# A change to a kernel

A Trainium2 kernel in raw Bass. Each change is traced through the code before it is run; then its result is given, and at the end why.

## The inputs

From the reference program:

~~~python
kernel_name = 'mk_seq_postln_d1_jaxref_r8_07f90b'
~~~

The reference program's inputs, by name, type and shape:

~~~text
L0_attn_x: float32 [16, 256, 128]
L0_attn_Wq: float32 [128, 128]
L0_attn_Wk: float32 [128, 128]
L0_attn_Wv: float32 [128, 128]
L0_attn_Wo: float32 [128, 128]
L0_attn_W_gamma: float32 [2, 64]
L0_attn_b_gamma: float32 [2, 64]
L0_attn_W_lambda: float32 [2, 64]
L0_attn_b_lambda: float32 [2, 64]
L0_ffn_w_gate: float32 [352, 128]
L0_ffn_w_up: float32 [352, 128]
L0_ffn_w_down: float32 [128, 352]
~~~

## The kernel

This version passes the check below. Parts that the changes do not touch are left out, as marked.

~~~python
from contextlib import ExitStack
import concourse.bass as bass
from concourse import mybir
ALU = mybir.AluOpType
ACT = mybir.ActivationFunctionType
AX = mybir.AxisListType
F32 = mybir.dt.float32
I32 = mybir.dt.int32
P = 128
BATCH, T, D = 16, 256, 128
H, DK = 2, 64
FF = 352
BLK = 16
TILES = BATCH * T // P
GT = 4
GW = GT * P
GROUPS = TILES // GT
SEQ = GW // T
PT = 2
PAIRS = TILES // PT
CH = [(0, P), (P, P), (2 * P, FF - 2 * P)]
FB = FF // BLK
DB = D // BLK
HW = PT * FF
NW = HW + PT * D
HB = HW // BLK
NB = NW // BLK
LN_EPS = 1e-5
NORM_MAX = 1e12
LOG_GAIN = 2.0 ** 20
LOG_FLOOR = 2.0 ** -62
EXP_BITS = 0x7F800000
ROUND_GAIN = 1.5 * 2.0 ** 22
SIXTH = (1.0 + 2.0 ** -22) / 6.0
SCALE_MIN = 1e-12
MID = P // 2 - 1
MARKS = 2 * GT
CUM_MAX = 76.0
SPAN_MAX = 64.0
PAIR_MAX = 75.0
GATE_MAX = 10.0
def postln_block(nc, xT_d, x_d, wqkv_d, wo_d, gates_d, wg_d, wu_d, wd_d, const_d, out_d):
    ctx = ExitStack()
    with ctx:
        def sb(name, shape, dt=F32):
            return ctx.enter_context(nc.sbuf_tensor(name, shape, dt))
        def sem(name):
            return ctx.enter_context(nc.semaphore(name))
# ... lines 49 to 58 left out
        neg_gain = sb("neg_gain", [P, 1])
        gain = sb("gain", [P, 1])
# ... lines 61 to 117 left out
        block_max = sb("block_max", [P, NB])
        block_scale = sb("block_scale", [P, 2, NB])
        block_inv = sb("block_inv", [P, NB])
        b_norm = sb("b_norm", [P, 2, NW])
        b_magic = sb("b_magic", [P, 2, NW])
        b_over = sb("b_over", [P, NW])
        b_sum = sb("b_sum", [P, 2, NW])
        b_exp = b_sum
        b_round = sb("b_round", [P, 2, NW])
        b_q = sb("b_q", [P, 2, NW])
        xqT = sb("xqT", [P, 2, PT, P])
        silu = sb("silu", [P, 2, PT, FF])
        hidden = sb("hidden", [P, PT * FF])
        hqT = sb("hqT", [P, 2, 3, PT, P])
        res2 = sb("res2", [P, 2, PT, P])
        stats2 = sb("stats2", [P, PT, 6])
# ... lines 134 to 138 left out
        ps = ctx.enter_context(nc.psum_tensor("ps", [P, 8, 512], F32))
# ... lines 140 to 145 left out
        ps_g, ps_up = ps[:, 0:2, 0:FF], ps[:, 2:4, 0:FF]
        ps_ht = ps[:, 4:6, :]
        ps_xt = ps[:, 6, 0:PT * P]
        ps_dn = ps[:, 7, 0:PT * P]
        names = """loaded_w loaded_wo loaded_c loaded_x0 loaded_x1 loaded_xr loaded_xtok loaded_ffn pads setup
            k_proj q_proj v_proj k_summed scored u_turned y_summed o_proj
            q_copied k_squared ss_logged k_rnormed lam_exp gam_exp inv_logged rho_done fall_done grow_done
            anchored crossed u_copied
            k_normed plus_one inv_done cum_done centred tailed gapped written u_grown u_moved v_copied masked y_done
            res_done stat_done agg_done eps_added rstd_done shifted x1_done
            w_amax w_sc w_pd w_iv w_nrm w_ex w_cc w_sum w_rnd w_qd w_turned w_copied
            x_turned x_copied gate_up siluted hidden amaxed scaled padded inverted
            normed exp_cut over_one magic summed rounded quantised h_turned h_copied down
            res2_done stat2_done agg2_done eps2_added rstd2_done shift2_done normed2
            stored_a stored_b
            marked spanned reached gate_reached judged counted far_known
            slow_x slow_proj slow_sq slow_ss slow_log slow_rn slow_kn slow_exp slow_plus slow_inv slow_rho
            slow_wr slow_zero slow_sel slow_rows slow_in slow_state slow_prod slow_sum slow_y slow_out
            slow_res slow_stat slow_agg slow_eps slow_pow slow_shift slow_x1""".split()
        S = {n: sem(n) for n in names}
        first_run = {}
        def after(eng, name, count):
            if isinstance(count, int) and count <= 0:
                return
            eng.wait_ge(S[name], count + first_run.get(name, 0))
        def cols(buf, p):
            return buf[:, p, :]
        def blocks(ap):
            return ap.rearrange("p (b k) -> p b k", k=BLK)
        def over_blocks(scales):
            n = scales.shape[-1]
            return scales.unsqueeze(2).to_broadcast([P, n, BLK])
        def all_steps(eng, step, step2):
            for j in range(4):
                step(j, j % 2, j // 2)
            with eng.Fori(2, GROUPS // 2) as i:
                step(2 * i, 0, i)
                step(2 * i + 1, 1, i)
            step2(0, 0, 0)
            step(GROUPS + 0, 0, GROUPS // 2)
            step2(1, 1, 0)
            step(GROUPS + 1, 1, GROUPS // 2)
            ffn_steps(eng, step2, 2)
        def live(j, lag):
            return not isinstance(j, int) or lag <= j < GROUPS + lag
        def ffn_steps(eng, step, first=0):
            for j in range(first, 10):
                step(j, j % 2, j // 2)
            with eng.Fori(5, PAIRS // 2) as i:
                step(2 * i, 0, i)
                step(2 * i + 1, 1, i)
            for j in range(PAIRS, PAIRS + 7):
                step(j, j % 2, j // 2)
        def live2(j, lag):
            return not isinstance(j, int) or lag <= j < PAIRS + lag
        def batch(j):
            return (0 if live2(j, 3) else HW), (NW if live2(j, 0) else HW)
        def second_run(eng, step):
            first_run.update({"x_turned": PAIRS, "x_copied": PAIRS, "gate_up": 2 * PAIRS, "siluted": PAIRS,
                              "hidden": PAIRS, "amaxed": 2 * PAIRS, "scaled": PAIRS + 3, "padded": PAIRS + 3,
                              "inverted": PAIRS + 3, "normed": 2 * PAIRS, "exp_cut": PAIRS + 3,
                              "over_one": PAIRS + 3, "magic": PAIRS + 3, "summed": PAIRS + 3, "rounded": PAIRS + 3,
                              "quantised": PAIRS + 3, "h_turned": PAIRS, "h_copied": 2 * PAIRS, "down": PAIRS,
                              "res2_done": PAIRS, "stat2_done": PAIRS, "agg2_done": PAIRS, "eps2_added": PAIRS,
                              "rstd2_done": PAIRS, "shift2_done": PAIRS, "normed2": PAIRS,
                              "stored_a": 8 * PAIRS, "stored_b": 8 * PAIRS})
            ffn_steps(eng, step)
            first_run.clear()
        def if_too_far(eng):
            eng.wait_ge(S["far_known"], 1)
            return eng.If(eng.value_load(too_far[0:1, 0:1]) > 0)
        def rounding(j):
            return not isinstance(j, int) or 0 <= j < PAIRS + 3
        w_flat, wq_flat, wt_flat, wc_flat = (w[:, :, :].rearrange("p c k -> p (c k)") for w in (w_raw, w_q, w_t, w_c))
        block = ctx.enter_context(nc.Block())
        @block.sync
        def _(sp):
            sp.dma_start(wqkv[:, :, :], wqkv_d).then_inc(S["loaded_w"], 16)
            sp.dma_start(xT[:, 0, :], xT_d[:, 0:GW]).then_inc(S["loaded_x0"], 16)
            sp.dma_start(consts[:, :, :], const_d).then_inc(S["loaded_c"], 16)
            sp.dma_start(gates[:, :], gates_d).then_inc(S["loaded_w"], 16)
            sp.dma_start(xT[:, 1, :], xT_d[:, GW:2 * GW]).then_inc(S["loaded_x1"], 16)
            sp.dma_start(w_raw[:, 0:2, :], wg_d[0:2 * P, :].rearrange("(c p) k -> p c k", p=P)).then_inc(S["loaded_ffn"], 16)
            sp.dma_start(w_raw[:, 3:5, :], wu_d[0:2 * P, :].rearrange("(c p) k -> p c k", p=P)).then_inc(S["loaded_ffn"], 16)
            sp.wait_ge(S["pads"], 1)
            sp.dma_start(w_raw[0:CH[2][1], 2, :], wg_d[2 * P:FF, :]).then_inc(S["loaded_ffn"], 16)
            sp.dma_start(w_raw[0:CH[2][1], 5, :], wu_d[2 * P:FF, :]).then_inc(S["loaded_ffn"], 16)
            sp.dma_start(w_raw[:, 6:9, :].rearrange("p c k -> p (c k)")[:, 0:FF], wd_d).then_inc(S["loaded_ffn"], 16)
            sp.dma_start(xT[:, 2:GROUPS, :].rearrange("p g t -> p (g t)"), xT_d[:, 2 * GW:]).then_inc(S["loaded_xr"], 16)
            sp.dma_start(wo[:, :], wo_d).then_inc(S["loaded_wo"], 16)
            sp.dma_start(x[:, :, :], x_d.rearrange("(t p) d -> p t d", p=P)).then_inc(S["loaded_xtok"], 16)
            def step(j, p, i):
                if not live2(j, 7):
                    return
                g = j - 7
                after(sp, "normed2", g + 1)
                dst = out_d[bass.ts(g, PT * P), :].rearrange("(t p) d -> p t d", p=P)
                sp.dma_start(dst, y_out[:, p ^ 1]).then_inc(S[("stored_a", "stored_b")[p ^ 1]], 16)
            ffn_steps(sp, step)
            sp.wait_ge(S["stored_a"], 8 * PAIRS)
            sp.wait_ge(S["stored_b"], 8 * PAIRS)
            with if_too_far(sp):
                sp.dma_start(x[:, :, :], x_d.rearrange("(t p) d -> p t d", p=P)).then_inc(S["slow_x"], 16)
                second_run(sp, step)
                sp.wait_ge(S["stored_a"], 16 * PAIRS)
                sp.wait_ge(S["stored_b"], 16 * PAIRS)
        @block.tensor
        def _(pe):
            pe.wait_ge(S["loaded_w"], 32)
            pe.wait_ge(S["loaded_c"], 16)
            def scores(g, p, s):
                after(pe, "v_copied", g + 1)
                after(pe, "q_copied", g + 1)
                for hd in range(H):
                    n, rows = H * s + hd, slice(DK * hd, DK * hd + DK)
                    after(pe, "crossed", 4 * (g - 1) + n + 1)
                    pe.matmul(ps_a[n][:, 0:2 * P], v_sb[rows, p, s * T:s * T + P],
                              q_sb[rows, p, s * T:(s + 1) * T], start=True, stop=True)
                for hd in range(H):
                    n, rows = H * s + hd, slice(DK * hd, DK * hd + DK)
                    pe.matmul(ps_a[n][:, 2 * P:3 * P], v_sb[rows, p, s * T + P:(s + 1) * T],
                              q_sb[rows, p, s * T + P:(s + 1) * T], start=True, stop=True).then_inc(S["scored"], 1)
# ... lines 268 to 340 left out
            def step2(j, p, i):
# ... lines 342 to 347 left out
                if isinstance(j, int) and j == 5:
                    pe.wait_ge(S["res_done"], GROUPS)
                    pe.wait_ge(S["w_copied"], 3)
                if live2(j, 2):
                    g = j - 2
                    after(pe, "quantised", g + 1)
                    after(pe, "x_copied", g)
                    for t in range(PT):
                        mm = pe.transpose(ps_xt[:, t * P:(t + 1) * P], b_q[:, p, HW + t * P:HW + (t + 1) * P], ident)
                    mm.then_inc(S["x_turned"], 1)
                if live2(j, 5):
                    g = j - 5
                    after(pe, "quantised", g + 4)
                    after(pe, "h_copied", 2 * g)
                    for c, (at, rows) in enumerate(CH):
                        for t in range(PT):
                            mm = pe.transpose(ps_ht[0:rows, c // 2, (2 * (c % 2) + t) * P:(2 * (c % 2) + t + 1) * P],
                                              b_q[:, p, t * FF + at:t * FF + at + rows], ident)
                    mm.then_inc(S["h_turned"], 1)
                if live2(j, 2):
                    g = j - 2
                    after(pe, "x_copied", g + 1)
                    after(pe, "siluted", g)
                    for t in range(PT):
                        mm = pe.matmul(ps_g[:, t, :], xqT[:, p, t, :], wgT[:, :], start=True, stop=True)
# ... lines 373 to 377 left out
                if isinstance(j, int) and j == PAIRS + 2 and not first_run:
                    pe.wait_ge(S["judged"], 1)
                    pe.wait_ge(S["x_copied"], PAIRS)
                    pe.matmul(ps_xt[0:1, 0:1], far[:, :], ones[:, 0:1], start=True, stop=True).then_inc(S["counted"], 1)
                if live2(j, 5):
# ... lines 383 to 385 left out
                    for t in range(PT):
# ... lines 387 to 389 left out
                        mm = pe.matmul(ps_dn[:, t * P:(t + 1) * P], ident,
                                       x1[:, bass.ds(PT * g + t, 1), :].rearrange("p t d -> p (t d)"),
                                       start=False, stop=True, skip_group_check=True)
                    mm.then_inc(S["down"], 1)
            all_steps(pe, step, step2)
            with if_too_far(pe):
# ... lines 396 to 417 left out
        def _(act):
# ... lines 419 to 421 left out
            def cross(g, p, units):
                for n in units:
                    after(act, "masked", 4 * g + n + 1)
                    nc.scalar.copy(a_sb[:, p, n, 1, :], ps_a[n][:, P:2 * P]).then_inc(S["crossed"], 1)
            def step(j, p, i):
                o = p ^ 1
                if live(j, 1):
# ... lines 429 to 431 left out
                    nc.scalar.activation(e_lam[:, :], cols(kn, o), ACT.Exp, scale=gates[:, 0:1],
                                         bias=gates[:, 1:2]).then_inc(S["lam_exp"], 1)
                    after(act, "inv_done", g)
                    nc.scalar.activation(e_gam[:, :], cols(kn, o), ACT.Exp, scale=neg_gates[:, 2:3],
                                         bias=neg_gates[:, 3:4]).then_inc(S["gam_exp"], 1)
                if live(j, 2):
                    g = j - 2
                    after(act, "y_done", g - 1)
                    nc.scalar.activation(cols(fall, p), cent[:, :], ACT.Exp, scale=-1.0,
                                         bias=zero[:, 0:1]).then_inc(S["fall_done"], 1)
                if live(j, 1):
                    g = j - 1
# ... lines 444 to 446 left out
                if live(j, 1):
                    g = j - 1
                    after(act, "inv_done", g + 1)
                    after(act, "cum_done", g)
                    nc.scalar.activation(log_inv[:, :], inv_rho[:, :], ACT.Ln, bias=zero[:, 0:1]).then_inc(S["inv_logged"], 1)
                if live(j, 0):
                    after(act, "k_proj", j + 1)
                    after(act, "k_summed", j)
                    nc.scalar.activation(k_sq[:, :], ps_k, ACT.Square).then_inc(S["k_squared"], 1)
                if live(j, 1):
# ... lines 457 to 459 left out
                    nc.scalar.activation(rho[:, :], log_inv[:, :], ACT.Exp, scale=-1.0,
                                         bias=zero[:, 0:1]).then_inc(S["rho_done"], 1)
                    after(act, "centred", g + 1)
                    after(act, "u_grown", g)
                    nc.scalar.activation(grow[:, :], cent[:, :], ACT.Exp, bias=zero[:, 0:1]).then_inc(S["grow_done"], 1)
                    after(act, "gapped", g + 1)
                    after(act, "u_moved", g)
                    nc.scalar.activation(anchor[:, :], gap[:, :], ACT.Exp, bias=zero[:, 0:1]).then_inc(S["anchored"], 1)
                    after(act, "y_summed", g - 1)
                    cross(g, o, (0, 1))
                if live(j, 0):
                    g = j
                    after(act, "k_summed", g + 1)
                    nc.scalar.activation(ss_log[:, :], ps_ss, ACT.Ln, scale=LOG_GAIN,
                                         bias=log_floor[:, 0:1]).then_inc(S["ss_logged"], 1)
                    after(act, "ss_logged", g + 1)
                    after(act, "k_normed", g)
                    nc.scalar.activation(k_rn[:, :], ss_log[:, :], ACT.Exp, scale=-0.5,
                                         bias=norm_bias[:, 0:1]).then_inc(S["k_rnormed"], 1)
                if live(j, 1):
                    cross(j - 1, o, (2, 3))
# ... lines 481 to 493 left out
            def step2(j, p, i):
# ... lines 495 to 500 left out
                if live2(j, 5):
                    g = j - 5
                    after(act, "h_turned", g + 1)
                    after(act, "down", g - 1)
                    nc.scalar.copy(hqT[:, o, 0:2].rearrange("p c t k -> p (c t k)"), ps_ht[:, 0, :]).then_inc(S["h_copied"], 1)
                    rows = CH[2][1]
                    nc.scalar.copy(hqT[0:rows, o, 2].rearrange("p t k -> p (t k)"),
                                   ps_ht[0:rows, 1, 0:PT * P]).then_inc(S["h_copied"], 1)
                if live2(j, 7):
                    g = j - 7
                    after(act, "shift2_done", g + 1)
                    after(act, ("stored_a", "stored_b")[o], 16 * (i - 4 + p))
                    for t in range(PT):
                        last = nc.scalar.activation(y_out[:, o, t, :], res2[:, o, t, :], ACT.Identity,
                                                    scale=rstd2[:, o, t:t + 1], bias=shift2[:, o, t:t + 1])
                    last.then_inc(S["normed2"], 1)
                if live2(j, 2):
                    g = j - 2
                    after(act, "gate_up", 2 * g + 1)
                    after(act, "hidden", g - 1)
                    nc.scalar.activation(silu[:, p], ps_g, ACT.Silu).then_inc(S["siluted"], 1)
                if live2(j, 5):
                    g = j - 5
                    after(act, "down", g + 1)
                    after(act, "normed2", g - 1)
                    nc.scalar.copy(res2[:, o].rearrange("p t d -> p (t d)"), ps_dn).then_inc(S["res2_done"], 1)
                if rounding(j):
                    lo, hi = batch(j)
                    after(act, "exp_cut", j + 1)
                    after(act, "rounded", j - 1)
                    nc.scalar.activation(b_over[:, lo:hi], b_exp[:, p, lo:hi], ACT.Relu, scale=ROUND_GAIN,
                                         bias=neg_gain[:, 0:1]).then_inc(S["over_one"], 1)
                    after(act, "over_one", j + 1)
                    nc.scalar.activation(b_magic[:, p, lo:hi], b_over[:, lo:hi], ACT.Identity,
                                         bias=gain[:, 0:1]).then_inc(S["magic"], 1)
            all_steps(act, step, step2)
            with if_too_far(act):
                nc.scalar.preload_act_table_set("natural_log_exp_and_others")
                with act.Fori(0, GROUPS) as g:
                    act.wait_ge(S["slow_proj"], g + 1)
                    nc.scalar.copy(q_sb[:, 0, :], ps[:, 1, :])
                    nc.scalar.copy(v_sb[:, 0, :], ps[:, 2, :])
                    nc.scalar.activation(k_sq[:, :], ps[:, 0, :], ACT.Square).then_inc(S["slow_sq"], 1)
                    act.wait_ge(S["slow_ss"], g + 1)
                    nc.scalar.activation(ss_log[:, :], ps[:, 3, :], ACT.Ln, scale=LOG_GAIN,
                                         bias=log_floor[:, 0:1]).then_inc(S["slow_log"], 1)
                    act.wait_ge(S["slow_log"], g + 1)
                    nc.scalar.activation(k_rn[:, :], ss_log[:, :], ACT.Exp, scale=-0.5,
                                         bias=norm_bias[:, 0:1]).then_inc(S["slow_rn"], 1)
                    act.wait_ge(S["slow_kn"], g + 1)
                    nc.scalar.activation(e_lam[:, :], kn[:, 0, :], ACT.Exp, scale=gates[:, 0:1], bias=gates[:, 1:2])
                    nc.scalar.activation(e_gam[:, :], kn[:, 0, :], ACT.Exp, scale=neg_gates[:, 2:3],
                                         bias=neg_gates[:, 3:4]).then_inc(S["slow_exp"], 1)
                act.wait_ge(S["slow_x1"], GROUPS + 1)
                second_run(act, step2)
        @block.vector
        def _(dve):
# ... lines 558 to 577 left out
            def weight_scales():
                dve.wait_ge(S["loaded_ffn"], 80)
                v.tensor_reduce(w_pad[:, :], blocks(w_flat), AX.X, ALU.max, apply_absolute_value=True).then_inc(S["w_amax"], 1)
                dve.wait_ge(S["w_amax"], 1)
                v.tensor_scalar(w_scale[:, :], w_pad[:, :], 1.0 / 6.0, SCALE_MIN, ALU.mult, ALU.max).then_inc(S["w_sc"], 1)
                v.tensor_scalar(w_pad[:, :], w_pad[:, :], SIXTH, SCALE_MIN, ALU.mult, ALU.max).then_inc(S["w_pd"], 1)
                dve.wait_ge(S["w_pd"], 1)
                v.reciprocal(w_inv[:, :], w_pad[:, :]).then_inc(S["w_iv"], 1)
            def weight_magic():
                dve.wait_ge(S["w_nrm"], 1)
                v.tensor_scalar(wt_flat.bitcast(I32), w_flat.bitcast(I32), EXP_BITS, None, ALU.bitwise_and).then_inc(S["w_ex"], 1)
                dve.wait_ge(S["w_ex"], 1)
                v.tensor_scalar(wc_flat, wt_flat, ROUND_GAIN, ROUND_GAIN, ALU.mult, ALU.max).then_inc(S["w_cc"], 1)
            def judge_reach():
                dve.wait_ge(S["marked"], GROUPS)
# ... lines 593 to 596 left out
                v.tensor_tensor(s3[:, :, 1], m3[:, :, 1], m3[:, :, 0], ALU.subtract).then_inc(S["spanned"], 1)
                v.tensor_reduce(reach[:, 1:2], m3[:, :, 1], AX.X, ALU.max).then_inc(S["reached"], 1)
                dve.wait_ge(S["spanned"], 1)
                v.tensor_reduce(reach[:, 0:1], spans[:, :], AX.X, ALU.max).then_inc(S["reached"], 1)
                s4 = spans[:, :].rearrange("p (s h) -> p s h", h=4)
                v.tensor_tensor(m4[:, :, 0], s4[:, :, 1], s4[:, :, 2], ALU.add).then_inc(S["spanned"], 1)
                dve.wait_ge(S["spanned"], 2)
                v.tensor_reduce(reach[:, 2:3], m4[:, :, 0], AX.X, ALU.max).then_inc(S["reached"], 1)
                v.tensor_tensor(abs_gates[:, :], gates[:, :], neg_gates[:, :], ALU.max).then_inc(S["gate_reached"], 1)
                dve.wait_ge(S["gate_reached"], 1)
                v.tensor_tensor(gate_reach[:, 0:1], abs_gates[:, 0:1], gates[:, 1:2], ALU.add)
                v.tensor_tensor(gate_reach[:, 1:2], abs_gates[:, 2:3], gates[:, 3:4], ALU.subtract).then_inc(S["gate_reached"], 1)
                dve.wait_ge(S["gate_reached"], 2)
                v.tensor_reduce(reach[:, 3:4], gate_reach[:, :], AX.X, ALU.max).then_inc(S["reached"], 1)
                dve.wait_ge(S["reached"], 4)
                v.tensor_tensor(reach[:, :], reach[:, :], reach_gain[:, :], ALU.mult).then_inc(S["reached"], 1)
                dve.wait_ge(S["reached"], 5)
                v.tensor_reduce(far[:, :], reach[:, :], AX.X, ALU.max).then_inc(S["reached"], 1)
                dve.wait_ge(S["reached"], 6)
                v.tensor_scalar(far[:, :], far[:, :], SPAN_MAX, None, ALU.is_gt).then_inc(S["judged"], 1)
            def mask(g, p, units):
                for n in units:
                    after(dve, "scored", 4 * g + n + 1)
                    pair = ps_a[n].rearrange("p (b t) -> p b t", b=3)[:, 0:3:2, :]
                    v.tensor_tensor(a_sb[:, p, n, 0:3:2, :], pair, causal.unsqueeze(1).to_broadcast([P, 2, P]),
                                    ALU.mult).then_inc(S["masked"], 1)
            def step(j, p, i):
# ... lines 624 to 643 left out
                if live(j, 1):
# ... lines 645 to 664 left out
                    v.scalar_tensor_tensor(out=wr[:, :], in0=rho[:, :], scalar=-1.0, in1=cols(kn, o),
                                           op0=ALU.add, op1=ALU.mult).then_inc(S["written"], 1)
                if live(j, 1):
                    after(dve, "y_summed", j - 2)
                    mask(j - 1, o, (0, 1))
                if live(j, 2):
# ... lines 671 to 674 left out
                    v.tensor_tensor(res[:, p].rearrange("p t d -> p (t d)"),
                                    x[:, bass.ts(g, GT), :].rearrange("p t d -> p (t d)"), ps_o,
                                    ALU.add).then_inc(S["res_done"], 1)
                if live(j, 1):
                    mask(j - 1, o, (2, 3))
# ... lines 680 to 686 left out
                if live(j, 2):
                    g = j - 2
                    after(dve, "res_done", g + 1)
                    for t in range(GT):
                        st = v.bn_stats(stats[:, t, :], res[:, p, t, :])
                    st.then_inc(S["stat_done"], 1)
                    after(dve, "stat_done", g + 1)
                    after(dve, "shifted", g - 1)
                if live(j, 1):
                    v.tensor_copy(marks[:, bass.ts(j - 1, MARKS)], cum[:, MID:GW:P // 2]).then_inc(S["marked"], 1)
                if live(j, 2):
                    for t in range(GT):
                        st = v.bn_aggr(mv[:, p, t, :], stats[:, t, :])
                    st.then_inc(S["agg_done"], 1)
                if isinstance(j, int) and j == 0:
                    weight_scales()
                if isinstance(j, int) and j == 1:
                    weight_magic()
            def step2(j, p, i):
# ... lines 706 to 708 left out
                if isinstance(j, int) and j == 7:
                    dve.wait_ge(S["x1_done"], GROUPS)
                if live2(j, 3):
                    g = j - 3
                    after(dve, "siluted", g + 1)
                    after(dve, "gate_up", 2 * (g + 1))
                    v.tensor_tensor(hidden[:, :].rearrange("p (t f) -> p t f", t=PT), silu[:, o], ps_up,
                                    ALU.mult).then_inc(S["hidden"], 1)
                if live2(j, 0):
                    src = x1[:, bass.ts(j, PT), :].rearrange("p t d -> p (t d)")
                    v.tensor_reduce(block_max[:, HB:NB], blocks(src), AX.X, ALU.max,
                                    apply_absolute_value=True).then_inc(S["amaxed"], 1)
                if live2(j, 6):
                    g = j - 6
                    after(dve, "res2_done", g + 1)
                    for t in range(PT):
                        st = v.bn_stats(stats2[:, t, :], res2[:, p, t, :])
                    st.then_inc(S["stat2_done"], 1)
                if live2(j, 3):
                    after(dve, "hidden", j - 2)
                    v.tensor_reduce(block_max[:, 0:HB], blocks(hidden[:, :]), AX.X, ALU.max,
                                    apply_absolute_value=True).then_inc(S["amaxed"], 1)
                if isinstance(j, int) and j == PAIRS and not first_run:
                    judge_reach()
                if isinstance(j, int) and j == PAIRS + 3 and not first_run:
                    dve.wait_ge(S["counted"], 1)
                    v.tensor_scalar(too_far[:, :], ps_xt[0:1, 0:1], 0.5, None, ALU.is_gt).then_inc(S["far_known"], 1)
                if rounding(j):
                    b = j
                    lo, hi = batch(b)
                    bl, bh = lo // BLK, hi // BLK
                    done = b + 1 if isinstance(b, int) and b < 3 else 2 * b - 1
                    if isinstance(b, int) and b >= PAIRS:
                        done = 2 * PAIRS - 3 + (b - PAIRS + 1)
                    if live2(j, 6):
                        after(dve, "stat2_done", j - 5)
                        after(dve, "shift2_done", j - 7)
                    after(dve, "amaxed", done)
                    after(dve, "quantised", b - 1)
                    v.tensor_scalar(block_scale[:, p, bl:bh], block_max[:, bl:bh], 1.0 / 6.0, SCALE_MIN,
                                    ALU.mult, ALU.max).then_inc(S["scaled"], 1)
                    v.tensor_scalar(block_max[:, bl:bh], block_max[:, bl:bh], SIXTH, SCALE_MIN,
                                    ALU.mult, ALU.max).then_inc(S["padded"], 1)
                if live2(j, 6):
                    g = j - 6
                    if isinstance(j, int) and not rounding(j):
                        after(dve, "stat2_done", g + 1)
                        after(dve, "shift2_done", g - 1)
                    for t in range(PT):
                        st = v.bn_aggr(mv2[:, p, t, :], stats2[:, t, :])
                    st.then_inc(S["agg2_done"], 1)
                if rounding(j):
                    after(dve, "padded", b + 1)
                    v.reciprocal(block_inv[:, bl:bh], block_max[:, bl:bh]).then_inc(S["inverted"], 1)
                    after(dve, "inverted", b + 1)
                    after(dve, "summed", b - 1)
                    if live2(j, 3):
                        v.tensor_tensor(blocks(b_norm[:, p, 0:HW]), blocks(hidden[:, :]),
                                        over_blocks(block_inv[:, 0:HB]), ALU.mult).then_inc(S["normed"], 1)
                    if live2(j, 0):
                        v.tensor_tensor(blocks(b_norm[:, p, HW:NW]), blocks(src),
                                        over_blocks(block_inv[:, HB:NB]), ALU.mult).then_inc(S["normed"], 1)
                if rounding(j - 1):
                    b = j - 1
                    lo, hi = batch(b)
                    after(dve, "summed", b + 1)
                    after(dve, "quantised", b - 1)
                    v.tensor_tensor(b_round[:, o, lo:hi], b_sum[:, o, lo:hi], b_magic[:, o, lo:hi],
                                    ALU.subtract).then_inc(S["rounded"], 1)
                if rounding(j):
                    b = j
                    lo, hi = batch(b)
                    after(dve, "normed", done)
                    v.tensor_scalar(b_exp[:, p, lo:hi].bitcast(I32), b_norm[:, p, lo:hi].bitcast(I32), EXP_BITS, None,
                                    ALU.bitwise_and).then_inc(S["exp_cut"], 1)
                if live2(j, 6):
                    g = j - 6
                    after(dve, "rstd2_done", g + 1)
                    after(dve, "normed2", g - 1)
                    v.scalar_tensor_tensor(out=shift2[:, p, :], in0=mv2[:, p, :, 0], scalar=-1.0, in1=rstd2[:, p, :],
                                           op0=ALU.mult, op1=ALU.mult).then_inc(S["shift2_done"], 1)
            all_steps(dve, step, step2)
            with if_too_far(dve):
                v.memset(one_plus[:, :], 0.0).then_inc(S["slow_prod"], 1)
                with dve.Fori(0, GROUPS) as g:
                    dve.wait_ge(S["slow_rn"], g + 1)
                    v.scalar_tensor_tensor(out=kn[:, 0, :], in0=k_rn[:, :], scalar=NORM_MAX, in1=ps[:, 0, :],
                                           op0=ALU.min, op1=ALU.mult).then_inc(S["slow_kn"], 1)
                    dve.wait_ge(S["slow_exp"], g + 1)
                    v.tensor_scalar(one_plus[:, :], e_lam[:, :], 1.0, None, ALU.add).then_inc(S["slow_plus"], 1)
                    dve.wait_ge(S["slow_plus"], g + 1)
                    v.scalar_tensor_tensor(out=inv_rho[:, :], in0=e_gam[:, :], scalar=1.0, in1=one_plus[:, :],
                                           op0=ALU.add, op1=ALU.mult).then_inc(S["slow_inv"], 1)
                    dve.wait_ge(S["slow_inv"], g + 1)
                    v.reciprocal(rho[:, :], inv_rho[:, :]).then_inc(S["slow_rho"], 1)
                    dve.wait_ge(S["slow_rho"], g + 1)
                    v.scalar_tensor_tensor(out=wr[:, :], in0=rho[:, :], scalar=-1.0, in1=kn[:, 0, :],
                                           op0=ALU.add, op1=ALU.mult).then_inc(S["slow_wr"], 1)
                    dve.wait_ge(S["slow_wr"], g + 1)
                    v.memset(y_sum[:, :], 0.0).then_inc(S["slow_sum"], 1)
                    with dve.Fori(0, DK) as n:
# ... lines 810 to 819 left out
                        dve.wait_ge(S["slow_sum"], g * (DK + 1) + n + 1)
                        v.tensor_tensor(y_sum[:, :], y_sum[:, :], cent[:, :], ALU.add).then_inc(S["slow_sum"], 1)
                    dve.wait_ge(S["slow_sum"], (g + 1) * (DK + 1))
                    v.tensor_scalar(yT[:, 0, :], y_sum[:, :], -1.0, None, ALU.mult).then_inc(S["slow_y"], 1)
                    dve.wait_ge(S["slow_out"], g + 1)
                    v.tensor_tensor(res[:, 0].rearrange("p t d -> p (t d)"),
                                    x[:, bass.ts(g, GT), :].rearrange("p t d -> p (t d)"), ps[:, 6, :],
                                    ALU.add).then_inc(S["slow_res"], 1)
                    dve.wait_ge(S["slow_res"], g + 1)
                    for t in range(GT):
                        st = v.bn_stats(stats[:, t, :], res[:, 0, t, :])
                    st.then_inc(S["slow_stat"], 1)
                    dve.wait_ge(S["slow_stat"], g + 1)
                    v.memset(far[:, :], 0.0)
                    for t in range(GT):
                        st = v.bn_aggr(mv[:, 0, t, :], stats[:, t, :])
                    st.then_inc(S["slow_agg"], 1)
                    dve.wait_ge(S["slow_x1"], g + 2)
                dve.wait_ge(S["slow_x1"], GROUPS + 1)
                second_run(dve, step2)
        @block.gpsimd
        def _(pool):
            gp = nc.gpsimd
            pool.wait_ge(S["setup"], 1)
            def step(j, p, i):
# ... lines 845 to 859 left out
                if live(j, 2):
                    g = j - 2
                    after(pool, "agg_done", g + 1)
                    gp.tensor_tensor(var_eps[:, p, :], mv[:, p, :, 1], eps[:, :], ALU.add).then_inc(S["eps_added"], 1)
                    gp.tensor_tensor(shifted[:, p], res[:, p], mv[:, p, :, 0:1].to_broadcast([P, GT, P]),
                                     ALU.subtract).then_inc(S["shifted"], 1)
# ... lines 866 to 872 left out
                if isinstance(j, int) and j == 0:
                    pool.wait_ge(S["w_iv"], 1)
                    gp.tensor_tensor(blocks(w_flat), blocks(w_flat), over_blocks(w_inv[:, :]), ALU.mult).then_inc(S["w_nrm"], 1)
                if isinstance(j, int) and j == 1:
                    pool.wait_ge(S["w_cc"], 1)
                    gp.tensor_tensor(wt_flat, wc_flat, w_flat, ALU.add).then_inc(S["w_sum"], 1)
                if isinstance(j, int) and j == 2:
                    pool.wait_ge(S["w_sum"], 1)
                    gp.tensor_tensor(w_flat, wt_flat, wc_flat, ALU.subtract).then_inc(S["w_rnd"], 1)
                if isinstance(j, int) and j == 3:
                    pool.wait_ge(S["w_rnd"], 1)
                    pool.wait_ge(S["w_sc"], 1)
                    gp.tensor_tensor(blocks(wq_flat), blocks(w_flat), over_blocks(w_scale[:, :]), ALU.mult).then_inc(S["w_qd"], 1)
            def step2(j, p, i):
                o = p ^ 1
                if live2(j, 6):
                    g = j - 6
                    after(pool, "agg2_done", g + 1)
                    gp.tensor_tensor(var_eps2[:, p, :], mv2[:, p, :, 1], eps[:, 0:PT], ALU.add).then_inc(S["eps2_added"], 1)
                    after(pool, "eps2_added", g + 1)
                    after(pool, "normed2", g - 1)
                    gp.tensor_tensor(rstd2[:, p, :], var_eps2[:, p, :], half[:, 0:PT], ALU.pow).then_inc(S["rstd2_done"], 1)
                if rounding(j - 1):
                    b = j - 1
                    lo, hi = batch(b)
                    after(pool, "rounded", b + 1)
                    after(pool, "scaled", b + 1)
                    after(pool, "x_turned", b - 1 if not isinstance(b, int) else min(b - 1, PAIRS))
                    after(pool, "h_turned", b - 4)
                    gp.tensor_tensor(blocks(b_q[:, o, lo:hi]), blocks(b_round[:, o, lo:hi]),
                                     over_blocks(block_scale[:, o, lo // BLK:hi // BLK]), ALU.mult).then_inc(S["quantised"], 1)
                if rounding(j):
                    b = j
                    lo, hi = batch(b)
                    after(pool, "magic", b + 1)
                    gp.tensor_tensor(b_sum[:, p, lo:hi], b_magic[:, p, lo:hi], b_norm[:, p, lo:hi],
                                     ALU.add).then_inc(S["summed"], 1)
            all_steps(pool, step, step2)
            with if_too_far(pool):
                gp.tensor_tensor(fold[:, :], ident[:, 0:DK], ident[:, DK:P], ALU.add).then_inc(S["slow_zero"], 1)
                pool.wait_ge(S["slow_zero"], 1)
                gp.memset(var_eps[:, 0, :], 0.0).then_inc(S["slow_x1"], 1)
                with pool.Fori(0, GROUPS) as g:
                    with pool.Fori(0, DK) as n:
# ... lines 917 to 920 left out
                    pool.wait_ge(S["slow_agg"], g + 1)
                    gp.tensor_tensor(var_eps[:, 0, :], mv[:, 0, :, 1], eps[:, :], ALU.add).then_inc(S["slow_eps"], 1)
                    gp.tensor_tensor(shifted[:, 0], res[:, 0], mv[:, 0, :, 0:1].to_broadcast([P, GT, P]),
                                     ALU.subtract).then_inc(S["slow_shift"], 1)
# ... lines 925 to 933 left out
def kernel(**inputs):
# ... lines 935 to 937 left out
    def arr(name):
        return np.asarray(inputs[name])
# ... lines 940 to 960 left out
    args = [nc.dram_tensor(n, a.shape, mybir.dt.from_np(a.dtype), kind="ExternalInput").ap() for n, a in arrays.items()]
    args.append(nc.dram_tensor("out", (BATCH * T, D), F32, kind="ExternalOutput").ap())
# ... lines 963 to 966 left out
~~~

## The check

Each version is built for the chip and then run in the instruction-level simulator with its race detector on. The run must end, and the outputs must be finite and agree with the reference within bounds. A version can fail by a data race, a semaphore race, a deadlock, NaN or inf, wrong values, a read of memory that it has not written, or a refusal by the build. The simulator fills memory that was never written with NaN and refuses most reads of bytes that still belong to an earlier tile.

## Change 1, to the kernel above

~~~diff
--- before.py
+++ after.py
@@ -155,7 +155,7 @@
             res_done stat_done agg_done eps_added rstd_done shifted x1_done
             w_amax w_sc w_pd w_iv w_nrm w_ex w_cc w_sum w_rnd w_qd w_turned w_copied
             x_turned x_copied gate_up siluted hidden amaxed scaled padded inverted
-            normed exp_cut over_one magic summed rounded quantised h_turned h_copied down
+            normed exp_cut over_one magic summed rounded quantised quantised_last h_turned h_copied down
             res2_done stat2_done agg2_done eps2_added rstd2_done shift2_done normed2
             stored_a stored_b
             marked spanned reached gate_reached judged counted far_known
@@ -204,8 +204,8 @@
             first_run.update({"x_turned": PAIRS, "x_copied": PAIRS, "gate_up": 2 * PAIRS, "siluted": PAIRS,
                               "hidden": PAIRS, "amaxed": 2 * PAIRS, "scaled": PAIRS + 3, "padded": PAIRS + 3,
                               "inverted": PAIRS + 3, "normed": 2 * PAIRS, "exp_cut": PAIRS + 3,
-                              "over_one": PAIRS + 3, "magic": PAIRS + 3, "summed": PAIRS + 3, "rounded": PAIRS + 3,
-                              "quantised": PAIRS + 3, "h_turned": PAIRS, "h_copied": 2 * PAIRS, "down": PAIRS,
+                              "over_one": PAIRS - 1, "magic": PAIRS + 3, "summed": PAIRS + 3, "rounded": PAIRS + 3,
+                              "quantised": PAIRS + 2, "quantised_last": 1, "h_turned": PAIRS, "h_copied": 2 * PAIRS, "down": PAIRS,
                               "res2_done": PAIRS, "stat2_done": PAIRS, "agg2_done": PAIRS, "eps2_added": PAIRS,
                               "rstd2_done": PAIRS, "shift2_done": PAIRS, "normed2": PAIRS,
                               "stored_a": 8 * PAIRS, "stored_b": 8 * PAIRS})
@@ -217,6 +217,10 @@
         def rounding(j):
             return not isinstance(j, int) or 0 <= j < PAIRS + 3
         w_flat, wq_flat, wt_flat, wc_flat = (w[:, :, :].rearrange("p c k -> p (c k)") for w in (w_raw, w_q, w_t, w_c))
+        def short(j):
+            return isinstance(j, int) and j < 3
+        def last_batch(j):
+            return isinstance(j, int) and j == PAIRS + 2
         block = ctx.enter_context(nc.Block())
         @block.sync
         def _(sp):
@@ -357,7 +361,10 @@
                     mm.then_inc(S["x_turned"], 1)
                 if live2(j, 5):
                     g = j - 5
-                    after(pe, "quantised", g + 4)
+                    if last_batch(j - 2):
+                        after(pe, "quantised_last", 1)
+                    else:
+                        after(pe, "quantised", g + 4)
                     after(pe, "h_copied", 2 * g)
                     for c, (at, rows) in enumerate(CH):
                         for t in range(PT):
@@ -519,20 +526,20 @@
                     after(act, "gate_up", 2 * g + 1)
                     after(act, "hidden", g - 1)
                     nc.scalar.activation(silu[:, p], ps_g, ACT.Silu).then_inc(S["siluted"], 1)
+                if rounding(j) and not short(j) and not last_batch(j):
+                    lo, hi = batch(j)
+                    after(act, "exp_cut", j + 1)
+                    after(act, "rounded", j - 1)
+                    nc.scalar.activation(b_over[:, lo:hi], b_exp[:, p, lo:hi], ACT.Relu, scale=ROUND_GAIN,
+                                         bias=neg_gain[:, 0:1]).then_inc(S["over_one"], 1)
+                    after(act, "over_one", j - 2)
+                    nc.scalar.activation(b_magic[:, p, lo:hi], b_over[:, lo:hi], ACT.Identity,
+                                         bias=gain[:, 0:1]).then_inc(S["magic"], 1)
                 if live2(j, 5):
                     g = j - 5
                     after(act, "down", g + 1)
                     after(act, "normed2", g - 1)
                     nc.scalar.copy(res2[:, o].rearrange("p t d -> p (t d)"), ps_dn).then_inc(S["res2_done"], 1)
-                if rounding(j):
-                    lo, hi = batch(j)
-                    after(act, "exp_cut", j + 1)
-                    after(act, "rounded", j - 1)
-                    nc.scalar.activation(b_over[:, lo:hi], b_exp[:, p, lo:hi], ACT.Relu, scale=ROUND_GAIN,
-                                         bias=neg_gain[:, 0:1]).then_inc(S["over_one"], 1)
-                    after(act, "over_one", j + 1)
-                    nc.scalar.activation(b_magic[:, p, lo:hi], b_over[:, lo:hi], ACT.Identity,
-                                         bias=gain[:, 0:1]).then_inc(S["magic"], 1)
             all_steps(act, step, step2)
             with if_too_far(act):
                 nc.scalar.preload_act_table_set("natural_log_exp_and_others")
@@ -718,12 +725,6 @@
                     src = x1[:, bass.ts(j, PT), :].rearrange("p t d -> p (t d)")
                     v.tensor_reduce(block_max[:, HB:NB], blocks(src), AX.X, ALU.max,
                                     apply_absolute_value=True).then_inc(S["amaxed"], 1)
-                if live2(j, 6):
-                    g = j - 6
-                    after(dve, "res2_done", g + 1)
-                    for t in range(PT):
-                        st = v.bn_stats(stats2[:, t, :], res2[:, p, t, :])
-                    st.then_inc(S["stat2_done"], 1)
                 if live2(j, 3):
                     after(dve, "hidden", j - 2)
                     v.tensor_reduce(block_max[:, 0:HB], blocks(hidden[:, :]), AX.X, ALU.max,
@@ -740,15 +741,32 @@
                     done = b + 1 if isinstance(b, int) and b < 3 else 2 * b - 1
                     if isinstance(b, int) and b >= PAIRS:
                         done = 2 * PAIRS - 3 + (b - PAIRS + 1)
-                    if live2(j, 6):
-                        after(dve, "stat2_done", j - 5)
-                        after(dve, "shift2_done", j - 7)
                     after(dve, "amaxed", done)
                     after(dve, "quantised", b - 1)
                     v.tensor_scalar(block_scale[:, p, bl:bh], block_max[:, bl:bh], 1.0 / 6.0, SCALE_MIN,
                                     ALU.mult, ALU.max).then_inc(S["scaled"], 1)
                     v.tensor_scalar(block_max[:, bl:bh], block_max[:, bl:bh], SIXTH, SCALE_MIN,
                                     ALU.mult, ALU.max).then_inc(S["padded"], 1)
+                    after(dve, "padded", b + 1)
+                    v.reciprocal(block_inv[:, bl:bh], block_max[:, bl:bh]).then_inc(S["inverted"], 1)
+                if live2(j, 6):
+                    g = j - 6
+                    after(dve, "res2_done", g + 1)
+                    for t in range(PT):
+                        st = v.bn_stats(stats2[:, t, :], res2[:, p, t, :])
+                    st.then_inc(S["stat2_done"], 1)
+                if rounding(j):
+                    after(dve, "inverted", b + 1)
+                    after(dve, "summed", b - 1)
+                    if live2(j, 6):
+                        after(dve, "stat2_done", j - 5)
+                        after(dve, "shift2_done", j - 7)
+                    if live2(j, 3):
+                        v.tensor_tensor(blocks(b_norm[:, p, 0:HW]), blocks(hidden[:, :]),
+                                        over_blocks(block_inv[:, 0:HB]), ALU.mult).then_inc(S["normed"], 1)
+                    if live2(j, 0):
+                        v.tensor_tensor(blocks(b_norm[:, p, HW:NW]), blocks(src),
+                                        over_blocks(block_inv[:, HB:NB]), ALU.mult).then_inc(S["normed"], 1)
                 if live2(j, 6):
                     g = j - 6
                     if isinstance(j, int) and not rounding(j):
@@ -757,17 +775,6 @@
                     for t in range(PT):
                         st = v.bn_aggr(mv2[:, p, t, :], stats2[:, t, :])
                     st.then_inc(S["agg2_done"], 1)
-                if rounding(j):
-                    after(dve, "padded", b + 1)
-                    v.reciprocal(block_inv[:, bl:bh], block_max[:, bl:bh]).then_inc(S["inverted"], 1)
-                    after(dve, "inverted", b + 1)
-                    after(dve, "summed", b - 1)
-                    if live2(j, 3):
-                        v.tensor_tensor(blocks(b_norm[:, p, 0:HW]), blocks(hidden[:, :]),
-                                        over_blocks(block_inv[:, 0:HB]), ALU.mult).then_inc(S["normed"], 1)
-                    if live2(j, 0):
-                        v.tensor_tensor(blocks(b_norm[:, p, HW:NW]), blocks(src),
-                                        over_blocks(block_inv[:, HB:NB]), ALU.mult).then_inc(S["normed"], 1)
                 if rounding(j - 1):
                     b = j - 1
                     lo, hi = batch(b)
@@ -775,12 +782,25 @@
                     after(dve, "quantised", b - 1)
                     v.tensor_tensor(b_round[:, o, lo:hi], b_sum[:, o, lo:hi], b_magic[:, o, lo:hi],
                                     ALU.subtract).then_inc(S["rounded"], 1)
+                    if last_batch(b):
+                        after(dve, "rounded", b + 1)
+                        after(dve, "h_turned", b - 4)
+                        v.tensor_tensor(blocks(b_q[:, o, lo:hi]), blocks(b_round[:, o, lo:hi]),
+                                        over_blocks(block_scale[:, o, lo // BLK:hi // BLK]), ALU.mult).then_inc(S["quantised_last"], 1)
                 if rounding(j):
                     b = j
                     lo, hi = batch(b)
                     after(dve, "normed", done)
                     v.tensor_scalar(b_exp[:, p, lo:hi].bitcast(I32), b_norm[:, p, lo:hi].bitcast(I32), EXP_BITS, None,
                                     ALU.bitwise_and).then_inc(S["exp_cut"], 1)
+                    if short(j) or last_batch(j):
+                        after(dve, "exp_cut", b + 1)
+                        v.tensor_scalar(b_magic[:, p, lo:hi], b_exp[:, p, lo:hi], ROUND_GAIN, ROUND_GAIN,
+                                        ALU.mult, ALU.max).then_inc(S["magic"], 1)
+                    if last_batch(j):
+                        after(dve, "magic", b + 1)
+                        v.tensor_tensor(b_sum[:, p, lo:hi], b_magic[:, p, lo:hi], b_norm[:, p, lo:hi],
+                                        ALU.add).then_inc(S["summed"], 1)
                 if live2(j, 6):
                     g = j - 6
                     after(dve, "rstd2_done", g + 1)
@@ -892,7 +912,7 @@
                     after(pool, "eps2_added", g + 1)
                     after(pool, "normed2", g - 1)
                     gp.tensor_tensor(rstd2[:, p, :], var_eps2[:, p, :], half[:, 0:PT], ALU.pow).then_inc(S["rstd2_done"], 1)
-                if rounding(j - 1):
+                if rounding(j - 1) and not last_batch(j - 1):
                     b = j - 1
                     lo, hi = batch(b)
                     after(pool, "rounded", b + 1)
@@ -901,7 +921,7 @@
                     after(pool, "h_turned", b - 4)
                     gp.tensor_tensor(blocks(b_q[:, o, lo:hi]), blocks(b_round[:, o, lo:hi]),
                                      over_blocks(block_scale[:, o, lo // BLK:hi // BLK]), ALU.mult).then_inc(S["quantised"], 1)
-                if rounding(j):
+                if rounding(j) and not last_batch(j):
                     b = j
                     lo, hi = batch(b)
                     after(pool, "magic", b + 1)
~~~

### Trace

1. Diff in order.
- Names: new semaphore `quantised_last`.
- `first_run`: `over_one` becomes PAIRS - 1, `quantised` PAIRS + 2, `quantised_last` 1.
- Helpers `short` (j<3) and `last_batch` (j=18, as PAIRS=16).
- PE: the last `h_turned` waits on `quantised_last`.
- ACT: Relu/Identity pair skipped for batches 0-2 and 18, moved ahead of the `res2` copy; `over_one` wait is j - 2.
- DVE: `bn_stats` moves behind the reciprocal; reciprocal and `normed` move earlier; new magic writes for batches 0-2 and 18; new sum and quantise for 18.
- Pool: `quantised` and `summed` skipped for 18.

2. Counts. Rounding batches are 0..18. ACT increments `over_one` for 3..17, which is 15 = PAIRS - 1. Its wait at j=3 is 1, at j=10 is 8, at j=17 is 15, each its own latest increment. `quantised` gets 0..17, which is 18 = PAIRS + 2. `magic` and `summed` still reach 19, so their unchanged offsets hold. In the second run `over_one` at j=3 waits 16 and `quantised_last` waits 2. All agree.

3. Who waits for the nineteenth `quantised`? PE x-turn needs g+1, at most 16. DVE needs b-1, at most 17. PE h-turn at j=19 has g=14 and needs 18, which exists; at j=20 `last_batch(18)` is true and the wait is `quantised_last` 1. Loop j values are expressions, so both helpers return False there; the loop covers 10..15 only, so no special batch falls in it.

4. `magic` now has two incrementing engines. Can a wait be met by the wrong one? DVE gives 1, 2, 3. ACT gives the fourth only after `exp_cut` 4. DVE issues that one at j=3 after `after(dve, "summed", b + 1)` with b=2, i.e. `summed` 3, and Pool gave that after `magic` 3. At the other end, `exp_cut` of batch 18 follows `summed` 18, hence `magic` 18 by ACT. The DVE increment to 19 is therefore ordered. `summed` is the same: DVE waits for Pool's 18 before adding its own nineteenth. No ambiguous meeting.

5. Bytes of `b_magic`. At j=2 DVE writes slot 0, last read by Pool's sum of batch 0 and DVE's rounding of batch 0. DVE has waited `summed` 2 by then, and `quantised` 1, which Pool gives after `rounded` 1. At j=3 ACT overwrites slot 1, last used by batch 1, and waits `rounded` 2. At j=18 slot 0 was last used by batch 16; `quantised` 17 covers it. Batch 0 covers HW:NW only, and its reader uses the same lo:hi.

6. `b_exp` is `b_sum`. Does a sum overwrite exponents still being read? For short batches Pool waits `magic` b+1, which comes from the DVE instruction reading them. For batch 18 DVE waits `exp_cut` 19 before the read and `magic` 19 before the overwrite. The read of the sum at j=19 waits `summed` 19. The Trainium skill says DVE's drain does not make a same-engine read-after-write safe, and each of these pairs carries a semaphore wait.

7. Last quantise at j=19: o=0, and `batch(18)` is (0, HW). `b_round[:, 0]` was written just before, and `rounded` 19 is waited for. `block_scale` came from the `scaled` instruction at j=18 on DVE; there is no wait by that name. The later `padded` instruction was waited for, then `inverted`, `normed`, `exp_cut` and more, all on the strictly FIFO queue the skill describes; completion of a later one is also what the kernel's single-increment loops use, and PE's use is behind the quantise itself. `b_q[0, 0:HW]` held batch 16, read by the h-turn with g=13; `h_turned` b-4 = 14 covers it. The dropped `x_turned` wait protects HW:NW, which is not written here.

8. Is that DVE engine legal there? Operands are SBUF tensors from partition 0, with the same broadcast form as the `normed` multiply. PE then reads slot p=0 at j=20 after `quantised_last`. Closed.

9. `b_over` is a single buffer, now first written at j=3. Rewriting it at j while the j-1 Identity reads it: `exp_cut` j+1 follows `summed` j, which follows `magic` j. For j=17 this gives `magic` 17. Closed.

10. Moved `bn_stats`. `stats2` was read by the previous `bn_aggr`; DVE waited `rstd2_done` at the end of the prior step, which Pool gives after `agg2_done`. The `stat2_done` and `shift2_done` waits now sit after `bn_stats` and still before `bn_aggr`. For j=19..21 the `not rounding(j)` branch supplies them. The reciprocal overwrites `block_inv`, whose earlier readers were covered by the `normed` wait; it reads `block_max` after `padded`.

11. Does the ACT reorder deadlock? At step j ACT waits `exp_cut` j+1 before copying `res2` of g=j-5. DVE before that `exp_cut` waits `res2_done` j-5, given by ACT at step j-1. It also needs `siluted` j-2 (ACT step j-1), `summed` j (Pool step j-1), `quantised` j-1 (Pool step j-1). The `rstd2_done` wait comes after `exp_cut`. At j=10: ACT gave `res2_done` 5 at step 9, and DVE asks for 5. No cycle. At j=19 DVE's `h_turned` 14 comes from PE step 18, whose `quantised` 17 comes from Pool step 17. PE's wait before `ps_dn` is on left-out lines; the printed copy still happens inside the same ACT step.

12. `res2[o]` overwritten at step j held g=j-7. `normed2` j-6 and, before it, `shift2_done` j-6 cover both readers, though ACT's `exp_cut` wait is gone at j=18.

13. Numbers. Relu(x·G - G) + G against max(x·G, G): x is a power of two or zero, so both give x·G or G, as `weight_magic` does. `neg_gain` setup is left out; its name and use fit.

14. Second run: `far_known` rises before the last quantise, but Pool's later `b_q` writes wait `rounded`, beyond DVE's own slow work. DVE has passed `res2_done` 16 by step 21, hence `down`, `h_turned` and `quantised_last`. Clean.

15. Weighing: the riskiest new access is DVE's write of `b_q[:, 0, 0:HW]`, closed by `after(dve, "h_turned", b - 4)`; next is shared `magic`, closed by the `summed` chain. No fault was found, so the forecast is that it passes.

Verdict before the run: it passes the check (chance of passing: 84 in 100).

### Result

The version passed the check.

## Why change 1 passed

A near version failed with a semaphore race:

~~~text
SemaphoreRace: DVE (I-3263) increments semaphore 178:quantised from 18 to 19 and is not ordered after PE (I-937)'s wait for it >= 18, which can be met by Pool (I-4158) (incremented it to 18) and also by this update: on hardware the wait may pass after either.
~~~

From that version to this one:

~~~diff
--- before.py
+++ after.py
@@ -156,5 +156,5 @@
             w_amax w_sc w_pd w_iv w_nrm w_ex w_cc w_sum w_rnd w_qd w_turned w_copied
             x_turned x_copied gate_up siluted hidden amaxed scaled padded inverted
-            normed exp_cut over_one magic summed rounded quantised h_turned h_copied down
+            normed exp_cut over_one magic summed rounded quantised quantised_last h_turned h_copied down
             res2_done stat2_done agg2_done eps2_added rstd2_done shift2_done normed2
             stored_a stored_b
@@ -206,5 +206,5 @@
                               "inverted": PAIRS + 3, "normed": 2 * PAIRS, "exp_cut": PAIRS + 3,
                               "over_one": PAIRS - 1, "magic": PAIRS + 3, "summed": PAIRS + 3, "rounded": PAIRS + 3,
-                              "quantised": PAIRS + 3, "h_turned": PAIRS, "h_copied": 2 * PAIRS, "down": PAIRS,
+                              "quantised": PAIRS + 2, "quantised_last": 1, "h_turned": PAIRS, "h_copied": 2 * PAIRS, "down": PAIRS,
                               "res2_done": PAIRS, "stat2_done": PAIRS, "agg2_done": PAIRS, "eps2_added": PAIRS,
                               "rstd2_done": PAIRS, "shift2_done": PAIRS, "normed2": PAIRS,
@@ -362,5 +362,8 @@
                 if live2(j, 5):
                     g = j - 5
-                    after(pe, "quantised", g + 4)
+                    if last_batch(j - 2):
+                        after(pe, "quantised_last", 1)
+                    else:
+                        after(pe, "quantised", g + 4)
                     after(pe, "h_copied", 2 * g)
                     for c, (at, rows) in enumerate(CH):
@@ -784,5 +787,5 @@
                         after(dve, "h_turned", b - 4)
                         v.tensor_tensor(blocks(b_q[:, o, lo:hi]), blocks(b_round[:, o, lo:hi]),
-                                        over_blocks(block_scale[:, o, lo // BLK:hi // BLK]), ALU.mult).then_inc(S["quantised"], 1)
+                                        over_blocks(block_scale[:, o, lo // BLK:hi // BLK]), ALU.mult).then_inc(S["quantised_last"], 1)
                 if rounding(j):
                     b = j
~~~

The easiest place to break is the last quantise, which moves from Pool to DVE at step 19 while Pool still makes `quantised` 1 to 18.

In the near version DVE's line ended in `.then_inc(S["quantised"], 1)` and raised it from 18 to 19. PE's `after(pe, "quantised", g + 4)` asks for 18 at g = 14, in step 19. DVE waits `after(dve, "h_turned", b - 4)`, that is 14, which PE gives in step 18, before its wait for 18. Nothing puts that wait, or Pool's increment to 18, before DVE's increment, so either increment could meet it. The message names the pair; that the wait is g = 14 follows from the printed count.

Now DVE increments `quantised_last`, and PE at j = 20, where `last_batch(j - 2)` holds, waits on that in place of `quantised`. `quantised` has Pool as its only incrementer and ends at 18, so `first_run` offsets it by PAIRS + 2 and `quantised_last` by 1. In the earlier passing kernel Pool made all 19 increments on one queue.

`magic` and `summed` are shared between engines, but `after(dve, "summed", b + 1)` places DVE's 19th `magic` after Pool's wait for 18, and the ACT's fourth after Pool's wait for 3. The pass shows this in the simulator; a chip is not run.

The trace in hindsight. Steps 2 and 3 decided it: `quantised` is raised by Pool for batches 0..17, and the one wait that needed a nineteenth now uses `quantised_last`. They treat this as a count; the semaphore-race question is asked only in step 4, of `magic` and `summed`, and never of why `quantised` had to be split, which is what the near version shows. Step 11 left the wait before `ps_dn` to left-out lines and step 13 took `neg_gain` by its name; the pass settles both in the simulator. Step 7's unnamed `scaled` dependence rests on DVE's strict FIFO and the waited instructions between.

To carry over. When one batch's work moves to another engine, list every wait on the semaphore it increments and check that each lower-valued wait, or else the increments it counted, is ordered before the new engine's increment; matching totals do not show this.
